# A change to a kernel

A Trainium2 kernel in raw Bass. Each change is traced through the code before it is run; then its result is given, and at the end why.

## The inputs

From the reference program:

~~~python
kernel_name = 'mk_pixart_resid_d1_seqx_r4_2f8f26'
~~~

The reference program's inputs, by name, type and shape:

~~~text
x: float32 [2, 1024, 256]
ctx_1024: float32 [2, 154, 256]
condB_tau: float32 [2]
fside_BxS2_0: float32 [2, 154]
L0_xcond_Wq: float32 [256, 256]
L0_xcond_bq: float32 [256]
L0_xcond_Wk: float32 [256, 256]
L0_xcond_bk: float32 [256]
L0_xcond_Wv: float32 [256, 256]
L0_xcond_bv: float32 [256]
L0_xcond_Wo: float32 [256, 256]
L0_xcond_bo: float32 [256]
L0_ffn_router_w: float32 [256, 8]
L0_ffn_router_b: float32 [8]
L0_ffn_w1: float32 [8, 256, 2048]
L0_ffn_b1: float32 [8, 2048]
L0_ffn_w2: float32 [8, 1024, 256]
L0_ffn_b2: float32 [8, 256]
~~~

## The kernel

This version passes the check below. Parts that the changes do not touch are left out, as marked.

~~~python
from contextlib import ExitStack
import numpy as np
import concourse.bass as bass
from concourse import mybir
ALU = mybir.AluOpType
ACT = mybir.ActivationFunctionType
AX_X = mybir.AxisListType.X
F32 = mybir.dt.float32
BF16 = mybir.dt.bfloat16
I32 = mybir.dt.int32
U32 = mybir.dt.uint32
P = 128
BATCH, SEQ, DIM = 2, 1024, 256
HEADS, HDIM = 16, 16
CTX = 154
CTX_PAD = 160
HEAD_ROWS = 128
REST = CTX - HEAD_ROWS
EXPERTS, HIDDEN = 8, 1024
EPS = 1e-5
SCALE = HDIM ** -0.5
TOKENS = BATCH * SEQ
TILES = TOKENS // P
CHUNK = 512
CHUNKS = TOKENS // CHUNK
CHUNKS_LAST = CHUNKS - 1
TPC = CHUNK // P
KD = DIM // P
GROUPS = HEADS // 4
SLOT_TILES = TOKENS // P + EXPERTS - 1
QUARTERS = 4
HQ = HIDDEN // QUARTERS
KH = HQ // P
HIDDEN_BLOCKS = 2 * KH
BANK = 512
Q_PARTS = (0, 0, 0, 1, 1, 2)
K_PARTS = (0, 1, 2, 0, 1, 0)
SPLIT = len(Q_PARTS) * HDIM
STACK = SPLIT + 3
STACK_T = STACK + 3
HEADS_PER_BANK = BANK // CTX
HALF_BANKS = -(-(HEADS // KD) // HEADS_PER_BANK)
SCORE_BANKS = KD * HALF_BANKS
UNITS_PER_GROUP = 5
UNITS = GROUPS * UNITS_PER_GROUP
EXPERT_W = KD * 2 * HQ + KH * DIM
EARLY_EXPERTS = 2
MAX_AT = ((-1, 20), (0, 1))
UNIT_AT = 3
OUT_PERIOD = 4
TURN_O, NORMALISE, TURN_ON, COPY_ON, PROJECT, RESIDUAL, NORM2, TURN_X2, COPY_X2, ROUTE, LOGITS = 2, 3, 4, 5, 5, 6, 8, 10, 11, 12, 13
STATS1_AT = {2: (-1, 1), 3: (0, 2)}
NORM1_AT = {2: (-1, 5), 3: (0, 6)}
Q_AT = {1: (-1, 2), 2: (-1, 11), 3: (0, 9)}
TURN_X, PROJECT_0, PROJECT_1, LESS_HIGH_0, LESS_HIGH_1, LESS_MID_0, LESS_MID_1 = 0, 2, 4, 5, 6, 8, 9
HALF = HEADS // KD
PAIRS = len(Q_PARTS)
PROBS = 6
WARM_UPS = 20
BUSY_BEFORE_O, BUSY_BEFORE_FIRST, BUSY_BEFORE_RANK = 5, 8, 4
BUSY_BEFORE_REST, BUSY_BEFORE_ROOMS, BUSY_BEFORE_FFN = 6, 3, 18
GATHERS = 4
RING = 3
ROUND_AT = 1.5 * 2.0 ** 30
MAX_TILES = TOKENS // P
ARGMAX_AT = {0: (CHUNKS_LAST, 2), 1: (CHUNKS_LAST, 6)}
RANK_AT = {0: (CHUNKS_LAST, 3), 1: (CHUNKS_LAST, 7)}
PLACE_AT = {0: (CHUNKS_LAST, 4), 1: (CHUNKS_LAST, 8)}
def constants():
    p = np.arange(P)
    parts = {
        "ident": np.eye(P),
        "rest_rows": ((p[:, None] // 32 == np.arange(4)[None, :]) & (p[:, None] % 32 < REST)) * 1.0,
        "upper": (p[:, None] < p[None, :]) * 1.0,
        "minus_lane": np.tile(-p, (P, 1)),
        "first_expert": np.tile(EXPERTS - np.arange(EXPERTS), (P, 1)),
        "room_rounded": np.tile(ROUND_AT + P * p, (P, 1)),
        "token_number": P * np.arange(TILES)[None, :] + p[:, None] + 1,
        "slot_start": np.tile(P * np.arange(SLOT_TILES), (P, 1)),
        "room_start": np.tile(TOKENS * np.arange(EXPERTS), (P, 1)),
        "of_expert": (p[:, None] // MAX_TILES == np.arange(EXPERTS)[None, :]) * 1.0,
        "within_room": P * (p % MAX_TILES)[:, None],
        "one8": np.ones((P, EXPERTS)),
        "spare_row": 1 + TOKENS + np.stack([np.tile(p[:, None], (1, SLOT_TILES)),
                                            P * np.arange(SLOT_TILES)[None, :] + p[:, None]], axis=1).reshape(P, -1),
        "carry": np.tile((np.arange(EXPERTS * TILES) % TILES > 0) * 1.0, (P, 1)),
    }
    at, spans = 0, {}
    for name, a in parts.items():
        spans[name] = (at, at + a.shape[1])
        at += a.shape[1]
    return np.concatenate([np.asarray(a, np.float32) for a in parts.values()], axis=1), spans
CONSTANTS, SPANS = constants()
FIRST_CONSTANTS = SPANS["rest_rows"][1]
def build(nc, x, ctx_t, tau, delta, wq, bq, wk, bk, wv, bv, wo, bo, rw, rb, weights, b1, b2, const, ones, minus_ones, out,
          q_parts, k_parts, d_parts, rows):
    ctx = ExitStack()
    early = ExitStack()
    with ctx:
        def sb(name, shape, dt=F32, stack=ctx):
            return stack.enter_context(nc.sbuf_tensor(name, shape, dt))
        def bank(name):
            return ctx.enter_context(nc.psum_tensor(name, [P, BANK], F32))
        def sem(name):
            return ctx.enter_context(nc.semaphore(name))
        consts = sb("consts", [P, CONSTANTS.shape[1]])
        slot_row = sb("slot_row", [P, 2, SLOT_TILES], U32)
        tile_expert = sb("tile_expert", [1, SLOT_TILES], I32)
        def const_of(name):
            return consts[:, SPANS[name][0]:SPANS[name][1]]
        ident = const_of("ident")
        warm = sb("warm", [P, CHUNK], BF16)
        ident_b = sb("ident_b", [P, P], BF16)[:, :]
        b1_sb = sb("b1_sb", [P, QUARTERS * EXPERTS, HIDDEN_BLOCKS])
        sb("first_experts", [P, EARLY_EXPERTS * EXPERT_W], stack=early)
        q_stack = sb("q_stack", [P, 3, HEADS, CHUNK], BF16, early)
        xn = sb("xn", [P, 2, TPC, DIM], stack=early)
        xn_t = sb("xn_t", [P, KD, CHUNK], stack=early)
        q_split = sb("q_split", [P, 2, KD, 3, CHUNK], BF16, early)
        k_stack = sb("k_stack", [P, BATCH, HEADS, CTX_PAD], BF16, early)
        wq_by_digit = sb("wq_by_digit", [P, KD, DIM], stack=early)
        minus_ident_b = sb("minus_ident_b", [P, P], BF16, early)
        row_max = sb("row_max", [P, 2, KD, TPC, HALF], stack=early)
        max_rest = sb("max_rest", [P, KD, TPC, HALF], stack=early)
        max_split = sb("max_split", [P, KD, TPC, 3, HALF], BF16, early)
        max_t = sb("max_t", [P, KD, CHUNK], BF16, early)
        v_main = sb("v_main", [P, BATCH, HEADS, 32], stack=early)
        v_rest = sb("v_rest", [P, BATCH, GROUPS, 4, 32], stack=early)
        x_sb = sb("x_sb", [P, TILES, DIM], stack=early)
        row_buf = sb("row_buf", [P, TPC, 2 * DIM], stack=early)
        bo_sb = sb("bo_sb", [P, DIM], stack=early)
        wo_sb = sb("wo_sb", [P, KD, DIM], stack=early)
        rw_sb = sb("rw_sb", [P, KD, EXPERTS], stack=early)
        rb_sb = sb("rb_sb", [P, EXPERTS], stack=early)
        bq_sb = sb("bq_sb", [P, KD], stack=early)
        bk_sb = sb("bk_sb", [P, KD], stack=early)
        bv_sb = sb("bv_sb", [P, DIM], stack=early)
        tau_sb = sb("tau_sb", [P, BATCH], stack=early)
        stats1 = sb("stats1", [P, TILES, 6], stack=early)
        mv1 = sb("mv1", [P, TILES, 2], stack=early)
        var1 = sb("var1", [P, TILES], stack=early)
        rstd1 = sb("rstd1", [P, TILES], stack=early)
        stats2 = sb("stats2", [P, TILES, 6], stack=early)
        mv2 = sb("mv2", [P, TILES, 2], stack=early)
        var2 = sb("var2", [P, TILES], stack=early)
        rstd2 = sb("rstd2", [P, TILES], stack=early)
        sigmoid_of = sb("sigmoid_of", [P, 1], stack=early)
        minus_half = sb("minus_half", [P, TPC], stack=early)
        logits = sb("logits", [P, TILES, EXPERTS], stack=early)
        upper_b = sb("upper_b", [P, P], BF16, early)
        ones_b = sb("ones_b", [P, P], BF16, early)
        setup = early.enter_context(ExitStack())
        q_rest = sb("q_rest", [P, KD, CHUNK], stack=setup)
        wq_sb = sb("wq_sb", [P, KD, DIM], stack=setup)
        wk_sb = sb("wk_sb", [P, KD, DIM], stack=setup)
        wk_by_digit = sb("wk_by_digit", [P, KD, DIM], stack=setup)
        wv_sb = sb("wv_sb", [P, KD, DIM], stack=setup)
        v_tmp = sb("v_tmp", [P, BATCH, 2, DIM], stack=setup)
        ctx_sb = sb("ctx_sb", [P, KD, BATCH, CTX_PAD], stack=setup)
        k_full = sb("k_full", [P, BATCH, KD, CTX_PAD], stack=setup)
        k_rest = sb("k_rest", [P, BATCH, KD, CTX_PAD], stack=setup)
        k_split = sb("k_split", [P, BATCH, KD, 3, CTX_PAD], BF16, setup)
        delta_sb = sb("delta_sb", [BATCH, CTX], stack=setup)
        delta_rest = sb("delta_rest", [BATCH, CTX], stack=setup)
        delta_split = sb("delta_split", [BATCH, 3, CTX], BF16, setup)
        setup.close()
        probs = sb("probs", [P, PROBS, CHUNK], stack=early)
        attn_t = sb("attn_t", [P, 2, GROUPS, CHUNK], stack=early)
        inverse = sb("inverse", [P, TPC, HEADS], stack=early)
        attn = sb("attn", [P, TPC, DIM], stack=early)
        attn_nt = sb("attn_nt", [P, TPC, KD, P], stack=early)
        x2n_t = sb("x2n_t", [P, TPC, KD, P], stack=early)
        best = sb("best", [P, TILES], stack=early)
        key = sb("key", [P, TPC, EXPERTS], stack=early)
        onehot_b = sb("onehot_b", [P, TILES, EXPERTS], BF16, early)
        before = sb("before", [P, CHUNKS, EXPERTS], BF16, early)
        chunk_count = sb("chunk_count", [P, EXPERTS], stack=early)
        place = sb("place", [P, TPC, EXPERTS], stack=early)
        slot = sb("slot", [P, TILES], stack=early)
        room = sb("room", [P, TILES], stack=early)
        slot_lane = sb("slot_lane", [P, TILES], stack=early)
        room_hot = sb("room_hot", [P, TILES, P], stack=early)
        token_at = sb("token_at", [P, TILES, P], stack=early)
        first_tokens = sb("first_tokens", [P, P], stack=early)
        room_tokens = sb("room_tokens", [P, P], stack=early)
        rounded = sb("rounded", [P, EXPERTS], stack=early)
        last_slot = sb("last_slot", [P, EXPERTS], stack=early)
        span_of = sb("span_of", [P, 2, EXPERTS], stack=early)
        room_span = sb("room_span", [P, 2], stack=early)
        room_slot = sb("room_slot", [P, 1], stack=early)
# ... lines 191 to 206 left out
        banks = [bank(f"bank{n}") for n in range(8)]
        score_ps, st_ps, o_ps, work_ps = banks[0:2], banks[2:4], banks[4:6], banks[6:8]
        h_ps, y_ps, xin_ps = banks[0:3], banks[3:6], banks[6:8]
        s_ident = sem("s_ident")
# ... lines 211 to 247 left out
        xt_ready = sem("xt_ready")
        xt_copied = sem("xt_copied")
# ... lines 250 to 310 left out
        def stack_slot(c):
            return (c + 2) % 3
        def route_due(c, i, table):
            return [chunk for chunk, at in table.items() if (c, i) == at]
        def out_ps(t):
            n = t % TPC if t >= TILES - TPC else 0
            return (work_ps, score_ps, st_ps, o_ps)[n]
        def slot_used(sem_of, engine, n, j):
            if j < RING:
                back = j + SLOT_TILES - max(i for i in range(SLOT_TILES) if i % RING == j)
            else:
                back = RING
            if not isinstance(n, int) or n >= back:
                engine.wait_ge(sem_of, n - back + 1)
        STEPS = SCORE_BANKS * TPC
        SCHEDULE = [(c, i) for c in range(-1, CHUNKS) for i in range(STEPS)] + [(CHUNKS, 0), (CHUNKS, 1)]
        def due(c, i, step):
            chunk, n = divmod(STEPS * (c - 1) + i - step, STEPS)
            return [TPC * chunk + n // OUT_PERIOD] if 0 <= chunk < CHUNKS - 1 and n in range(0, TPC * OUT_PERIOD, OUT_PERIOD) else []
        def score_bank(c, i):
            return (score_ps + st_ps)[i % 4] if c == 0 else score_ps[i % 2]
        def unit_due(c, i, lag):
            chunk, unit = divmod(STEPS * c + i - UNIT_AT - lag, STEPS)
            return [(chunk, unit)] if 0 <= chunk < CHUNKS and unit < UNITS else []
        def q_due(c, i, step):
            return [chunk for chunk, at in Q_AT.items() if STEPS * c + i == STEPS * at[0] + at[1] + step]
        def ln_due(c, i, table):
            return [chunk for chunk, at in table.items() if (c, i) == at]
        def q_ps(c):
            return o_ps if c == 2 else work_ps
        def max_due(c, i):
            return [(c - at[0], m) for m, at in enumerate(MAX_AT) if i == at[1] and 0 <= c - at[0] < CHUNKS]
        def stack_at(h):
            return KD * (h % HALF) + h // HALF
        def score_step(i):
            bank_of, t = divmod(i, TPC)
            m, n = divmod(bank_of, HALF_BANKS)
            first = HEADS_PER_BANK * n
            return t, m, first, min(HEADS_PER_BANK, HALF - first)
        def by_digit(w, m):
            return w[:, :, P * m:P * (m + 1)].rearrange("p k (h d) -> p k d h", d=HDIM)
        @block.sync
        def _(sp):
            def load_x(c):
                sp.dma_start(x_sb[:, TPC * c:TPC * (c + 1), :],
                             x[CHUNK * c:CHUNK * (c + 1), :].rearrange("(t p) d -> p t d", p=P)).then_inc(s_x[c], 16)
# ... lines 357 to 364 left out
            def q_rows(c, n):
                return q_stack[n:SPLIT:PAIRS, stack_slot(c), :, :]
            def load_first_q(m):
                for n, part in enumerate(Q_PARTS):
                    if part == 0:
                        continue
                    if n == Q_PARTS.index(1):
                        sp.wait_ge(first_mid, m + 1)
                    if n == Q_PARTS.index(2):
                        sp.wait_ge(first_low, m + 1)
                    sp.dma_start(q_rows(0, n)[:, m::KD, :], q_split[:, 0, m, part, :]).then_inc(first_q_loaded[m], 16)
# ... lines 376 to 386 left out
            def load_k(b):
                sp.wait_ge(k_split_done, b + 1)
                for n, part in enumerate(K_PARTS):
                    sp.dma_start(k_stack[n:SPLIT:PAIRS, b, :, 0:CTX], k_split[:, b, :, part, 0:CTX]).then_inc(k_loaded[b], 16)
            def load_d(b):
                src = d_parts[b].rearrange("w (o s) -> w o s", o=1).to_broadcast([3, HEADS, CTX])
                sp.dma_start(k_stack[SPLIT:STACK, b, :, 0:CTX], src).then_inc(k_loaded[b], 16)
            def store_rows(t):
                sp.wait_ge(ln2_done, t + 1)
                sp.dma_start(rows[P * t:P * (t + 1), :], row_buf[:, t % TPC, :]).then_inc(rows_stored[t % TPC], 16)
            def load_experts(q, first, last):
                for e in range(first, last):
                    sp.dma_start(w_sb[:, (q % 2) * EXPERTS + e, :], weights[q, :, e, :]).then_inc(s_quarter[q], 16)
# ... lines 400 to 462 left out
            def power(var, rstd, mv, t0, n, signal):
                pool.tensor_scalar(var[:, t0:t0 + n], mv[:, t0:t0 + n, 1], EPS, None, ALU.add).then_inc(pool_step, 1)
                count[0] += 1
                pool.wait_ge(pool_step, count[0])
                pool.tensor_tensor(rstd[:, t0:t0 + n], var[:, t0:t0 + n], minus_half[:, 0:n],
                                   ALU.pow).then_inc(signal, 1)
            count = [0]
            def power1(c):
                pool.wait_ge(ln1_stats, c + 1)
                if c == 0:
                    pool.wait_ge(pool_ready, 2)
                power(var1, rstd1, mv1, TPC * c, TPC, rstd1_done)
            def add_bo(c):
                pool.wait_ge(ln1_done, c + 1)
                if c == 0:
                    pool.wait_ge(s_bo, 16)
                at = x_sb[:, TPC * c:TPC * (c + 1), :]
                pool.tensor_tensor(at, at, bo_sb[:, :].rearrange("p (o n) -> p o n", o=1).to_broadcast([P, TPC, DIM]),
                                   ALU.add).then_inc(x_biased, 1)
            def power2(t):
                pool.wait_ge(ln2_stats, t + 1)
                power(var2, rstd2, mv2, t, 1, rstd2_done)
            def load_ones(c, signal):
                for row in range(SPLIT, STACK):
                    pool.dma_start(q_stack[row:row + 1, stack_slot(c), :, :],
                                   ones[row - SPLIT:row - SPLIT + 1, :].rearrange("o (h s) -> o h s", s=CHUNK)).then_inc(signal, 16)
            def load_minus_ones():
                for row in range(STACK, STACK_T):
                    pool.dma_start(k_stack[row:row + 1, :, :, :].rearrange("o b h s -> o (b h) s"),
                                   minus_ones[row - STACK:row - STACK + 1, :].rearrange("o (h s) -> o h s", s=CTX_PAD)
                                   ).then_inc(minus_loaded, 16)
# ... lines 494 to 496 left out
            pool.wait_ge(s_v_inputs, 32)
            pool.wait_ge(s_ident, 16)
            pool.wait_ge(pool_ready, 5)
            mask = const_of("rest_rows")
            wide = mask.rearrange("p (o j q) -> p o j q", o=1, q=1).to_broadcast([P, GROUPS, 4, HDIM])
            for b in range(BATCH):
                pool.wait_ge(v_copied, b + 1)
                pool.tensor_tensor(v_main[:, b, :, 0:HDIM], v_tmp[:, b, 0, :].rearrange("p (h d) -> p h d", d=HDIM),
                                   bv_sb[:, :].rearrange("p (h d) -> p h d", d=HDIM), ALU.add).then_inc(v_done, 1)
                pool.tensor_tensor(v_tmp[:, b, 1, :], v_tmp[:, b, 1, :], bv_sb[:, :], ALU.add).then_inc(v_biased, 1)
                pool.wait_ge(v_biased, b + 1)
                pool.tensor_tensor(v_rest[:, b, :, :, 0:HDIM],
                                   v_tmp[:, b, 1, :].rearrange("p (g j d) -> p g j d", g=GROUPS, j=4), wide,
                                   ALU.mult).then_inc(v_done, 1)
                pool.tensor_copy(v_rest[:, b, :, :, HDIM],
                                 mask.rearrange("p (o j) -> p o j", o=1).to_broadcast([P, GROUPS, 4])).then_inc(v_done, 1)
            pool.memset(v_main[:, :, :, HDIM:HDIM + 1], 1.0).then_inc(v_done, 1)
            def split_k1(out, *ins):
                pool.wait_ge(k1_step, split_k1.done)
                split_k1.done += 1
                if len(ins) == 1:
                    return pool.tensor_copy(out, ins[0])
                return pool.tensor_tensor(out, ins[0], ins[1], ALU.subtract)
            split_k1.done = 0
            k1 = [k_split[:, 1, :, part, :] for part in range(3)]
            pool.wait_ge(k_full_done, KD)
            split_k1(k1[0], k_full[:, 1, :, :]).then_inc(k1_step, 1)
            split_k1(k_rest[:, 1, :, :], k_full[:, 1, :, :], k1[0]).then_inc(k1_step, 1)
            split_k1(k1[1], k_rest[:, 1, :, :]).then_inc(k1_step, 1)
            split_k1(k1[2], k_rest[:, 1, :, :], k1[1]).then_inc(k_split_done, 1)
            for c, i in SCHEDULE:
                for t in due(c, i, RESIDUAL):
                    power2(t)
                for chunk in ln_due(c, i, STATS1_AT):
                    power1(chunk)
                if (c, i) == (-1, 3):
                    load_minus_ones()
                    load_ones(1, ones_loaded)
                    load_ones(2, ones_loaded)
                if (c, i) == (-1, 9):
                    add_bo(0)
                    add_bo(1)
                if (c, i) == (0, 8):
                    add_bo(2)
                if (c, i) == (0, 14):
                    add_bo(3)
            for t in range(TILES - TPC, TILES):
                power2(t)
            pool.wait_ge(routed, 2)
            pool.wait_ge(zeros_stored, 16)
            for n in range(TPC):
                pool.wait_ge(rows_stored[n], 16 * CHUNKS)
            def gather(j):
                if j >= GATHERS:
                    pool.wait_ge(xin_ready, j - GATHERS + 1)
                    pool.wait_ge(y_started, j - GATHERS + 1)
                pool.indirect_dma_start(slot_in[:, j % GATHERS, :], None, rows,
                                        bass.IndirectOffsetOnAxis(slot_row[:, 0, j:j + 1], 0)).then_inc(gathered[j % GATHERS], 16)
            for j in range(GATHERS):
                gather(j)
            pool.wait_ge(s_biases, 32)
            for j in range(SLOT_TILES):
                expert = pool.value_load(tile_expert[0:1, j:j + 1], min_val=0, max_val=EXPERTS - 1)
                pool.wait_ge(gathered[j % GATHERS], 16 * (j // GATHERS + 1))
                pool.tensor_tensor(y_acc[:, j, :], slot_in[:, j % GATHERS, DIM:2 * DIM],
                                   b2_sb[:, bass.ds(expert, 1), :].rearrange("p o n -> p (o n)"),
                                   ALU.add).then_inc(y_started, 1)
                if j + GATHERS < SLOT_TILES:
                    gather(j + GATHERS)
            for j in range(SLOT_TILES):
                pool.wait_ge(y_added, SLOT_TILES * (QUARTERS - 1) + j + 1)
                pool.indirect_dma_start(out, bass.IndirectOffsetOnAxis(slot_row[:, 1, j:j + 1], 0), y_acc[:, j, :],
                                        None).then_inc(s_out, 16)
            pool.wait_ge(s_out, 16 * SLOT_TILES)
        @block.tensor
        def _(pe):
            def keep_busy(n, ps):
                for _ in range(n):
                    pe.matmul(ps[:, :], warm[:, 0:P], warm[:, :], start=True, stop=True)
            pe.wait_ge(warm_ready, 1)
            keep_busy(WARM_UPS, st_ps[0])
            def turn_x(c):
                pe.wait_ge(ln1_done, c + 1)
                if c == 1:
                    pe.wait_ge(q_rest_done, KD)
                if c == 2:
                    pe.wait_ge(k_full_done, KD)
                if c == 3:
                    pe.wait_ge(q_low, KD)
                    pe.wait_ge(mt_copied, KD)
                for k in range(KD):
                    for t in range(TPC):
                        ins = pe.transpose(q_ps(c)[k][:, P * t:P * (t + 1)], xn[:, c % 2, t, P * k:P * (k + 1)], ident)
                    ins.then_inc(xt_ready, 1)
            def project_q(c, m):
                pe.wait_ge(xt_copied, KD * (c + 1))
                if c == 0:
                    pe.wait_ge(wq_ready, KD)
                for k in range(KD):
                    ins = pe.matmul(q_ps(c)[m][:, :], wq_by_digit[:, k, P * m:P * (m + 1)], xn_t[:, k, :],
                                    start=(k == 0), stop=(k == KD - 1))
                ins.then_inc(q_ready, 1)
            def less(c, m, part):
                if part == 0:
                    pe.wait_ge(q_high, KD * c + m + 1)
                    pe.wait_ge(minus_ready, 1)
                else:
                    pe.wait_ge(q_mid, KD * (c - 1) + m + 1)
                pe.matmul(q_ps(c)[m][:, :], minus_ident_b[:, :], q_split[:, c % 2, m, part, :], start=False, stop=True,
                          skip_group_check=True).then_inc(q_less, 1)
            def scores(c, i):
                n = STEPS * c + i
                if n == 0:
                    pe.wait_ge(pool_ready, 5)
                    pe.wait_ge(ones_first, 48)
                if c == 1 and i == 0:
                    pe.wait_ge(ones_loaded, 96)
                if i == 0 and c in (0, 2):
                    pe.wait_ge(k_loaded[c // 2], 16 * (PAIRS + 1))
                if c == 0 and i % (TPC * HALF_BANKS) == 0:
                    pe.wait_ge(first_q_loaded[i // (TPC * HALF_BANKS)], 16 * PAIRS)
                if c > 0 and i == 0:
                    pe.wait_ge(q_loaded[c], 16 * PAIRS)
                if n == 2:
                    pe.wait_ge(v_copied, BATCH)
                if c == 0 and n >= 4:
                    pe.wait_ge(max_done, n - 3)
                if c > 0:
                    pe.wait_ge(max_done, n - 1)
                t, m, first, heads = score_step(i)
                for n in range(heads):
                    at = KD * (first + n) + m
                    ins = pe.matmul(score_bank(c, i)[:, CTX * n:CTX * (n + 1)],
                                    q_stack[0:STACK, stack_slot(c), at, P * t:P * (t + 1)],
                                    k_stack[0:STACK, c // 2, at, 0:CTX], start=True, stop=True)
                ins.then_inc(score_ready, 1)
            def turn_max(c, m):
                pe.wait_ge(max_parts, KD * c + m + 1)
                pe.wait_ge(ident_ready, 1)
                phase = c + MAX_AT[m][0]
                if KD * c + m > 0:
                    pe.wait_ge(mt_copied, KD * c + m)
                pe.wait_ge(q_low, KD * (CHUNKS - 1 if c >= 1 else 1))
                if m == 0 and phase >= 1:
                    pe.wait_ge(on_copied, TPC * phase)
                    pe.wait_ge(x2t_copied, TPC * phase - 1)
                if m == 1 and phase >= 2:
                    pe.wait_ge(x2t_copied, TPC * (phase - 1))
                turned = work_ps[1][0:3 * HALF, 0:CHUNK // 2].bitcast(BF16)
                for t in range(TPC):
                    ins = pe.transpose(turned[:, P * t:P * (t + 1)],
                                       max_split[:, m, t, :, :].rearrange("p w h -> p (w h)"), ident_b)
                ins.then_inc(mt_ready, 1)
            def scores_t(c, u):
                n = UNITS * c + u
                if n == 0:
                    pe.wait_ge(v_done, 3 * BATCH + 1)
                    pe.wait_ge(minus_loaded, 48)
                if u % (UNITS // KD) == 0:
                    pe.wait_ge(max_loaded[u // (UNITS // KD)], 16 * (c + 1))
                if n >= 2:
                    pe.wait_ge(probs_ready, n - 1)
                g, j = u // UNITS_PER_GROUP, u % UNITS_PER_GROUP - 1
                if j < 0:
                    for j in range(4):
                        ins = pe.matmul(st_ps[n % 2][32 * j:32 * j + 32, :],
                                        k_stack[0:STACK_T, c // 2, stack_at(4 * g + j), HEAD_ROWS:CTX_PAD],
                                        q_stack[0:STACK_T, stack_slot(c), stack_at(4 * g + j), :], start=True, stop=True)
                else:
                    ins = pe.matmul(st_ps[n % 2][:, :], k_stack[0:STACK_T, c // 2, stack_at(4 * g + j), 0:HEAD_ROWS],
                                    q_stack[0:STACK_T, stack_slot(c), stack_at(4 * g + j), :], start=True, stop=True)
                ins.then_inc(st_ready, 1)
            def values_rest(c, g):
                group = GROUPS * c + g
                pe.wait_ge(probs_ready, UNITS_PER_GROUP * group + 1)
                if group == 0:
                    pe.wait_ge(q_low, KD * 2)
                if group >= 2:
                    pe.wait_ge(o_copied, group - 1)
                pe.matmul(o_ps[group % 2][:, :], v_rest[:, c // 2, g, :, :].rearrange("p j n -> p (j n)"),
                          probs[:, UNITS_PER_GROUP * group % PROBS, :], start=True, stop=False,
                          skip_group_check=True).then_inc(pv_done, 1)
            def values(c, g):
                group = GROUPS * c + g
                n = UNITS_PER_GROUP * group + 1
                pe.wait_ge(probs_ready, n + 4)
                for j in range(4):
                    pe.matmul(o_ps[group % 2][32 * j:32 * j + 32, :], v_main[:, c // 2, 4 * g + j, :],
                              probs[:, (n + j) % PROBS, :], start=False, stop=True,
                              skip_group_check=True).then_inc(pv_done, 1)
            def rank(c, ps):
                pe.wait_ge(onehot_done, c + 1)
                pe.wait_ge(before_done, c + 1)
                if c == 0:
                    pe.wait_ge(max_done, STEPS * CHUNKS)
                if c == 1:
                    pe.wait_ge(rank_read, 1)
                if c == 2:
                    pe.wait_ge(on_ready, TILES)
                def all_tiles(ap, n):
                    return ap.rearrange("p (o e) -> p o e", o=1).to_broadcast([P, n, EXPERTS])
                ranks = ps[:, 0:TPC * EXPERTS]
                if c == CHUNKS - 1:
                    totals = ps[:, TPC * EXPERTS:(TPC + 1) * EXPERTS]
                    pe.matmul(totals, ones_b[:, :], before[:, c, :], start=True, stop=False)
                    for t in range(TPC):
                        pe.matmul(totals, ones_b[:, :], onehot_b[:, TPC * c + t, :], start=False, stop=(t == TPC - 1))
                pe.matmul(ranks, upper_b[:, :], onehot_b[:, TPC * c:TPC * (c + 1), :].rearrange("p t e -> p (t e)"),
                          start=True, stop=False)
                for t in range(TPC - 1):
                    pe.matmul(ranks[:, EXPERTS * (t + 1):].rearrange("p (t e) -> p t e", e=EXPERTS), ones_b[:, :],
                              all_tiles(onehot_b[:, TPC * c + t, :], TPC - 1 - t), start=False, stop=False)
                pe.matmul(ranks.rearrange("p (t e) -> p t e", e=EXPERTS), ones_b[:, :], all_tiles(before[:, c, :], TPC),
                          start=False, stop=True).then_inc(rank_ready, 1)
            def collect(first, last, ps, signal):
                for t in range(first, last):
                    pe.wait_ge(hots_done, t + 1)
                    ins = pe.matmul(ps[:, 0:P], room_hot[:, t, :], token_at[:, t, :], start=(t == first), stop=(t == last - 1))
                ins.then_inc(signal, 1)
            def turn_o(t):
                c = t // TPC
                pe.wait_ge(o_copied, GROUPS * (c + 1))
                if t > 0 and t % TPC == 0:
                    pe.wait_ge(logits_done, t)
                elif t > 0 and c < CHUNKS - 1:
                    pe.wait_ge(x2_done, t)
                if c == CHUNKS - 1:
                    pe.wait_ge(rank_read, CHUNKS - 2)
                    pe.wait_ge(max_done, STEPS * CHUNKS)
                    pe.wait_ge(probs_ready, UNITS * CHUNKS)
                pe.wait_ge(q_low, KD * (CHUNKS - 1))
                for g in range(GROUPS):
                    ins = pe.transpose(out_ps(t)[0][:, P * g:P * (g + 1)],
                                       attn_t[:, c % 2, g, P * (t % TPC):P * (t % TPC + 1)], ident)
                ins.then_inc(o_turned, 1)
            def turn_on(t):
                pe.wait_ge(on_ready, t + 1)
                if t > 0 and t % TPC == 0:
                    pe.wait_ge(x2t_copied, t)
                elif t % TPC >= 2 and t < TILES - TPC:
                    pe.wait_ge(x2t_copied, t - 1)
                pe.wait_ge(mt_copied, min(KD * (t // TPC + 2), KD * CHUNKS))
                for k in range(KD):
                    ins = pe.transpose(out_ps(t)[1][:, P * k:P * (k + 1)], attn[:, t % TPC, P * k:P * (k + 1)], ident)
                ins.then_inc(on_turned, 1)
            def project_out(t):
                pe.wait_ge(on_copied, t + 1)
                if t % TPC >= 2 and t < TILES - TPC:
                    pe.wait_ge(logits_done, t - 1)
                if t == TILES - 1:
                    pe.wait_ge(rank_read, CHUNKS - 1)
                if t == 0:
                    pe.wait_ge(s_out_weights, 48)
                for k in range(KD):
                    ins = pe.matmul(out_ps(t)[0][:, 0:DIM], attn_nt[:, t % TPC, k, :], wo_sb[:, k, :],
                                    start=(k == 0), stop=(k == KD - 1))
                ins.then_inc(proj_ready, 1)
            def turn_x2(t):
                pe.wait_ge(ln2_done, t + 1)
                if t % TPC == TPC - 1:
                    pe.wait_ge(mt_copied, min(KD * (t // TPC + 2) + 1, KD * CHUNKS))
                if t % TPC < TPC - 1 and t < TILES - TPC:
                    pe.wait_ge(on_copied, t + 2)
                if t == TILES - 1:
                    pe.wait_ge(first_copied, 1)
                for k in range(KD):
                    ins = pe.transpose(out_ps(t)[1][:, P * k:P * (k + 1)], row_buf[:, t % TPC, P * k:P * (k + 1)], ident)
                ins.then_inc(x2t_ready, 1)
            def route(t):
                pe.wait_ge(x2t_copied, t + 1)
                if t % TPC < TPC - 2 and t < TILES - TPC:
                    pe.wait_ge(on_ready, t + 3)
                elif t < TILES - TPC:
                    pe.wait_ge(x2_done, TPC * (t // TPC + 1))
                    pe.wait_ge(logits_done, t)
                else:
                    pe.wait_ge(x2_done, t + 1)
                for k in range(KD):
                    ins = pe.matmul(out_ps(t)[0][:, 0:EXPERTS], x2n_t[:, t % TPC, k, :], rw_sb[:, k, :],
                                    start=(k == 0), stop=(k == KD - 1))
                ins.then_inc(logits_ready, 1)
            def project_k(b, ps):
                for m in range(KD):
                    for k in range(KD):
                        ins = pe.matmul(ps[m][:, 0:CTX_PAD], wk_by_digit[:, k, P * m:P * (m + 1)], ctx_sb[:, k, b, :],
                                        start=(k == 0), stop=(k == KD - 1))
                    ins.then_inc(k_ready, 1)
            pe.wait_ge(s_ident, 16)
            turn_x(0)
            pe.wait_ge(wk_ready, KD)
            project_k(0, score_ps)
            for m in range(KD):
                project_q(0, m)
            project_k(1, o_ps)
            pe.wait_ge(s_v_inputs, 32)
            for b in range(BATCH):
                for k in range(KD):
                    ins = pe.matmul(st_ps[b][:, 0:DIM], ctx_sb[:, k, b, 0:HEAD_ROWS], wv_sb[:, k, :],
                                    start=(k == 0), stop=(k == KD - 1))
                for j in range(4):
                    for k in range(KD):
                        ins = pe.matmul(st_ps[b][32 * j:32 * j + 32, DIM:2 * DIM], ctx_sb[:, k, b, HEAD_ROWS:CTX_PAD],
                                        wv_sb[:, k, :], start=(k == 0), stop=(k == KD - 1))
                ins.then_inc(v_ready, 1)
            pe.wait_ge(k_split_done, 1)
            for c, i in SCHEDULE:
                for at, do in ((TURN_X, turn_x), (PROJECT_0, lambda chunk: project_q(chunk, 0)),
                               (PROJECT_1, lambda chunk: project_q(chunk, 1)),
                               (LESS_HIGH_0, lambda chunk: less(chunk, 0, 0)), (LESS_HIGH_1, lambda chunk: less(chunk, 1, 0)),
                               (LESS_MID_0, lambda chunk: less(chunk, 0, 1)), (LESS_MID_1, lambda chunk: less(chunk, 1, 1))):
                    for chunk in q_due(c, i, at):
                        do(chunk)
                if c + 1 < CHUNKS:
                    scores(c + 1, i)
                for chunk, unit in unit_due(c, i, 0):
                    scores_t(chunk, unit)
                for chunk, unit in unit_due(c, i, 1):
                    if unit % UNITS_PER_GROUP == 0:
                        values_rest(chunk, unit // UNITS_PER_GROUP)
                    if unit % UNITS_PER_GROUP == UNITS_PER_GROUP - 1:
                        values(chunk, unit // UNITS_PER_GROUP)
                for chunk in route_due(c, i, RANK_AT):
                    rank(chunk, score_ps[0])
                for chunk, m in max_due(c, i):
                    turn_max(chunk, m)
                for at, step in ((ROUTE, route), (TURN_O, turn_o), (PROJECT, project_out), (TURN_X2, turn_x2),
                                 (TURN_ON, turn_on)):
                    for t in due(c, i, at):
                        step(t)
            pe.wait_ge(max_done, STEPS * CHUNKS)
            pe.wait_ge(rank_read, CHUNKS - 2)
            keep_busy(BUSY_BEFORE_O, score_ps[1])
            for step in (turn_o, turn_on):
                for t in range(TILES - TPC, TILES):
                    step(t)
            for t in range(TILES - TPC, TILES):
                if t == TILES - 1:
                    rank(CHUNKS - 2, out_ps(t)[0])
                project_out(t)
            pe.wait_ge(on_copied, TILES)
            keep_busy(BUSY_BEFORE_FIRST, score_ps[1])
            collect(0, TILES - TPC, out_ps(TILES - 1)[1], first_ready)
            for step in (turn_x2, route):
                for t in range(TILES - TPC, TILES):
                    step(t)
            keep_busy(BUSY_BEFORE_RANK, o_ps[1])
            rank(CHUNKS - 1, score_ps[0])
            keep_busy(BUSY_BEFORE_REST, o_ps[1])
            collect(TILES - TPC, TILES, work_ps[1], rest_ready)
            keep_busy(BUSY_BEFORE_ROOMS, o_ps[1])
            pe.wait_ge(rooms_done, 2)
            pe.matmul(st_ps[0][:, 0:SLOT_TILES], room_tokens[:, :], room_to_slot[:, :], start=True,
                      stop=True).then_inc(info_ready, 1)
            keep_busy(BUSY_BEFORE_FFN, o_ps[1])
            experts = [None] * SLOT_TILES
            def load_expert(j):
                experts[j] = pe.value_load(tile_expert[0:1, j:j + 1], min_val=0, max_val=EXPERTS - 1)
            def turn_in(j):
                pe.wait_ge(gathered[j % GATHERS], 16 * (j // GATHERS + 1))
                if j >= 2:
                    pe.wait_ge(xin_copied, j - 1)
                for k in range(KD):
                    ins = pe.transpose(xin_ps[j % 2][:, P * k:P * (k + 1)], slot_in[:, j % GATHERS, P * k:P * (k + 1)], ident)
                ins.then_inc(xin_ready, 1)
            def up(n, j):
                slot_used(biased, pe, n, j)
                pe.wait_ge(w1_moved, n + 1)
                for m in range(HIDDEN_BLOCKS):
                    for k in range(KD):
                        ins = pe.matmul(h_ps[j % RING][:, P * m:P * (m + 1)], w1_now[:, j % RING, k, P * m:P * (m + 1)],
                                        slot_xt[:, j, k, :], start=(k == 0), stop=(k == KD - 1))
                ins.then_inc(h_ready, 1)
            def down(n, j, buffer):
                slot_used(y_added, pe, n, j)
                pe.wait_ge(u_ready, n + 1)
                for k in range(KH):
                    at = KD * 2 * HQ + k * DIM
                    ins = pe.matmul(y_ps[j % RING][:, 0:DIM], act_ut[:, j % RING, k, :],
                                    w_sb[:, bass.ds(buffer + experts[j], 1), at:at + DIM].rearrange("p o n -> p (o n)"),
                                    start=(k == 0), stop=(k == KH - 1))
                ins.then_inc(y_ready, 1)
            pe.wait_ge(routed, 2)
            load_expert(0)
            turn_in(0)
            turn_in(1)
            for j in range(SLOT_TILES):
                pe.wait_ge(xin_copied, j + 1)
                up(j, j)
                if j + 1 < SLOT_TILES:
                    load_expert(j + 1)
                if j + 2 < SLOT_TILES:
                    turn_in(j + 2)
                if j >= 2:
                    down(j - 2, j - 2, 0)
            with pe.Fori(1, QUARTERS, 1) as q:
                buffer = pe.snap((q % 2) * EXPERTS)
                other = pe.snap(((q + 1) % 2) * EXPERTS)
                for j in range(SLOT_TILES):
                    n = SLOT_TILES * q + j
                    up(n, j)
                    down(n - 2, (j - 2) % SLOT_TILES, buffer if j >= 2 else other)
            n = SLOT_TILES * QUARTERS
            for back in (2, 1):
                down(n - back, SLOT_TILES - back, ((QUARTERS - 1) % 2) * EXPERTS)
        @block.scalar
        def _(act):
            def copy_xt(c):
                for k in range(KD):
                    act.wait_ge(xt_ready, KD * c + k + 1)
                    if c >= 1 and k == 0:
                        act.wait_ge(q_ready, KD * c)
                    act.activation(xn_t[:, k, :], q_ps(c)[k][:, :], ACT.Copy).then_inc(xt_copied, 1)
            def q_part(c, m, part):
                return act.activation(q_split[:, c % 2, m, part, :], q_ps(c)[m][:, :], ACT.Identity, bias=bq_sb[:, m:m + 1])
            def q_highs(c, m):
                act.wait_ge(q_ready, KD * c + m + 1)
                if c == 0:
                    act.wait_ge(s_q_bias, 16)
                if c == 2:
                    act.wait_ge(first_q_loaded[m], 16 * PAIRS)
                if c == 3:
                    act.wait_ge(q_loaded[1], 16 * PAIRS)
                q_part(c, m, 0).then_inc(q_high, 1)
            def q_mids(c, m):
                act.wait_ge(q_less, 2 * KD * (c - 1) + m + 1)
                q_part(c, m, 1).then_inc(q_mid, 1)
            def q_lows(c, m):
                act.wait_ge(q_less, 2 * KD * (c - 1) + KD + m + 1)
                q_part(c, m, 2).then_inc(q_low, 1)
            def load_first_high(m, pairs):
                act.wait_ge(q_high, m + 1)
                for n, part in enumerate(Q_PARTS):
                    if n in pairs:
                        act.dma_start(q_stack[n:SPLIT:PAIRS, stack_slot(0), m::KD, :],
                                      q_split[:, 0, m, 0, :]).then_inc(first_q_loaded[m], 16)
            def copy_max(c, m):
                act.wait_ge(mt_ready, KD * c + m + 1)
                if c >= 1:
                    act.wait_ge(max_loaded[m], 16 * c)
                act.activation(max_t[0:3 * HALF, m, :], work_ps[1][0:3 * HALF, 0:CHUNK // 2].bitcast(BF16),
                               ACT.Copy).then_inc(mt_copied, 1)
            def load_max(c, m):
                act.wait_ge(mt_copied, KD * c + m + 1)
                act.dma_start(q_stack[STACK:STACK_T, stack_slot(c), m::KD, :],
                              max_t[0:3 * HALF, m, :]).then_inc(max_loaded[m], 16)
            def exps(c, u):
                n = UNITS * c + u
                act.wait_ge(st_ready, n + 1)
                if n >= PROBS:
                    act.wait_ge(pv_done, n - PROBS + 1)
                act.activation(probs[:, n % PROBS, :], st_ps[n % 2][:, :], ACT.Exp, scale=SCALE).then_inc(probs_ready, 1)
            def copy_o(c, g):
                group = GROUPS * c + g
                act.wait_ge(pv_done, UNITS_PER_GROUP * (group + 1))
                if c >= 2:
                    act.wait_ge(o_turned, TPC * (c - 1))
                act.activation(attn_t[:, c % 2, g, :], o_ps[group % 2][:, :], ACT.Copy).then_inc(o_copied, 1)
            def copy_on(t):
                act.wait_ge(on_turned, t + 1)
                if t >= TPC:
                    act.wait_ge(proj_ready, t - TPC + 1)
                act.activation(attn_nt[:, t % TPC, :, :].rearrange("p k n -> p (k n)"), out_ps(t)[1][:, 0:DIM],
                               ACT.Copy).then_inc(on_copied, 1)
            def copy_x2(t):
                act.wait_ge(x2t_ready, t + 1)
                if t >= TPC:
                    act.wait_ge(logits_ready, t - TPC + 1)
                act.activation(x2n_t[:, t % TPC, :, :].rearrange("p k n -> p (k n)"), out_ps(t)[1][:, 0:DIM],
                               ACT.Copy).then_inc(x2t_copied, 1)
# ... lines 966 to 1011 left out
            def copy_in(j):
                act.wait_ge(xin_ready, j + 1)
                act.activation(slot_xt[:, j, :, :].rearrange("p k n -> p (k n)"), xin_ps[j % 2][:, 0:DIM],
                               ACT.Copy).then_inc(xin_copied, 1)
            def move_w1(n, j, buffer):
                slot_used(h_ready, act, n, j)
                act.activation(w1_now[:, j % RING, :, :].rearrange("p k n -> p (k n)"),
                               w_sb[:, bass.ds(buffer + experts[j], 1), 0:KD * 2 * HQ].rearrange("p o n -> p (o n)"),
                               ACT.Copy).then_inc(w1_moved, 1)
            def gates(n, j):
                slot_used(u_ready, act, n, j)
                act.wait_ge(biased, n + 1)
                act.activation(gate[:, j % RING, :, :], hidden[:, j % RING, KH:2 * KH, :], ACT.Sigmoid).then_inc(gate_ready, 1)
            def load_expert(j):
                experts[j] = act.value_load(tile_expert[0:1, j:j + 1], min_val=0, max_val=EXPERTS - 1)
# ... lines 1027 to 1055 left out
        def _(dve):
            count = [0]
            def step(ins):
                ins.then_inc(dve_step, 1)
                count[0] += 1
            def settle():
                dve.wait_ge(dve_step, count[0])
            def split3(full, rest, high, mid, low, signal):
                settle()
                step(dve.tensor_copy(high, full))
                settle()
                step(dve.tensor_tensor(rest, full, high, ALU.subtract))
                settle()
                step(dve.tensor_copy(mid, rest))
                settle()
                dve.tensor_tensor(low, rest, mid, ALU.subtract).then_inc(signal, 1)
            def stats1_of(c):
                dve.wait_ge(s_x[c], 16)
                for t in range(TPC * c, TPC * (c + 1)):
                    step(dve.bn_stats(stats1[:, t, :], x_sb[:, t, :]))
                settle()
                for t in range(TPC * c, TPC * (c + 1)):
                    ins = dve.bn_aggr(mv1[:, t, :], stats1[:, t, :])
                ins.then_inc(ln1_stats, 1)
            def norm1(c):
                dve.wait_ge(rstd1_done, c + 1)
                if c >= 2:
                    dve.wait_ge(xt_ready, KD * (c - 1))
                for t in range(TPC):
                    n = TPC * c + t
                    ins = dve.tensor_scalar(xn[:, c % 2, t, :], x_sb[:, n, :], mv1[:, n, 0:1], rstd1[:, n:n + 1],
                                            ALU.subtract, ALU.mult)
                ins.then_inc(ln1_done, 1)
            def rest_of_first_q(m):
                dve.wait_ge(q_high, m + 1)
                dve.scalar_tensor_tensor(q_rest[:, m, :], work_ps[m][:, :], bq_sb[:, m:m + 1], q_split[:, 0, m, 0, :],
                                         ALU.add, ALU.subtract).then_inc(q_rest_done, 1)
                dve.wait_ge(q_rest_done, m + 1)
                dve.tensor_copy(q_split[:, 0, m, 1, :], q_rest[:, m, :]).then_inc(first_mid, 1)
                dve.wait_ge(first_mid, m + 1)
                dve.tensor_tensor(q_split[:, 0, m, 2, :], q_rest[:, m, :], q_split[:, 0, m, 1, :],
                                  ALU.subtract).then_inc(first_low, 1)
# ... lines 1098 to 1106 left out
            def split_k0():
                split3(k_full[:, 0, :, :], k_rest[:, 0, :, :], k_split[:, 0, :, 0, :], k_split[:, 0, :, 1, :],
                       k_split[:, 0, :, 2, :], k_split_done)
# ... lines 1110 to 1113 left out
            dve.wait_ge(s_k_bias, 32)
            scale_k(0, score_ps)
            split_k0()
            dve.wait_ge(s_q_bias, 16)
# ... lines 1118 to 1122 left out
            norm1(1)
            scale_k(1, o_ps)
            dve.wait_ge(s_ident, 16)
            dve.tensor_scalar(minus_ident_b[:, :], ident, -1.0, None, ALU.mult).then_inc(minus_ready, 1)
# ... lines 1127 to 1132 left out
            def maxes(c, i):
                n = STEPS * c + i
                t, m, first, k = score_step(i)
                dve.wait_ge(score_ready, n + 1)
                dve.tensor_reduce(row_max[:, c % 2, m, t, first:first + k],
                                  score_bank(c, i)[:, 0:k * CTX].rearrange("p (h s) -> p h s", s=CTX), AX_X,
                                  ALU.max).then_inc(max_done, 1)
            def split_max(c, m):
                dve.wait_ge(max_done, STEPS * c + STEPS // KD * (m + 1))
                if c >= 1:
                    dve.wait_ge(mt_ready, KD * (c - 1) + m + 1)
                split3(row_max[:, c % 2, m, :, :], max_rest[:, m, :, :], max_split[:, m, :, 0, :], max_split[:, m, :, 1, :],
                       max_split[:, m, :, 2, :], max_parts)
# ... lines 1146 to 1165 left out
            def stats2_of(t):
                dve.wait_ge(x2_done, t + 1)
                step(dve.bn_stats(stats2[:, t, :], row_buf[:, t % TPC, DIM:2 * DIM]))
                settle()
                dve.bn_aggr(mv2[:, t, :], stats2[:, t, :]).then_inc(ln2_stats, 1)
            def norm2(t):
                dve.wait_ge(rstd2_done, t + 1)
                dve.tensor_scalar(row_buf[:, t % TPC, 0:DIM], row_buf[:, t % TPC, DIM:2 * DIM], mv2[:, t, 0:1],
                                  rstd2[:, t:t + 1], ALU.subtract, ALU.mult).then_inc(ln2_done, 1)
            def logits_of(t):
                dve.wait_ge(logits_ready, t + 1)
                if t == 0:
                    dve.wait_ge(s_out_weights, 48)
                dve.tensor_tensor(logits[:, t, :], out_ps(t)[0][:, 0:EXPERTS], rb_sb[:, :], ALU.add).then_inc(logits_done, 1)
            def wide_e(ap):
                return ap.rearrange("p (t o) -> p t o", o=1).to_broadcast([P, TPC, EXPERTS])
            def row_e(ap):
                return ap.rearrange("p (o e) -> p o e", o=1).to_broadcast([P, TPC, EXPERTS])
# ... lines 1184 to 1196 left out
            def count_before(c):
                dve.wait_ge(onehot_done, c)
                step(dve.tensor_reduce(chunk_count[:, :], onehot_b[:, TPC * (c - 1):TPC * c, :].rearrange("p t e -> p e t"),
                                       AX_X, ALU.add))
                settle()
                if c == 1:
                    dve.wait_ge(before_done, 1)
                dve.tensor_tensor(before[:, c, :], before[:, c - 1, :], chunk_count[:, :], ALU.add).then_inc(before_done, 1)
# ... lines 1205 to 1215 left out
            def hots_of(c):
                settle()
                for t in range(TPC * c, TPC * (c + 1)):
                    dve.tensor_scalar(room_hot[:, t, :], const_of("room_rounded"), room[:, t:t + 1], None, ALU.is_equal)
                    dve.tensor_scalar(token_at[:, t, :], const_of("minus_lane"), slot_lane[:, t:t + 1],
                                      const_of("token_number")[:, t:t + 1], ALU.is_equal, ALU.mult).then_inc(hots_done, 1)
            for c, i in SCHEDULE:
# ... lines 1223 to 1234 left out
                for chunk in route_due(c, i, PLACE_AT):
                    place_of(chunk, score_ps[0])
                    hots_of(chunk)
                for chunk in ln_due(c, i, STATS1_AT):
# ... lines 1239 to 1255 left out
            argmax(CHUNKS - 1)
            place_of(CHUNKS - 1, score_ps[0])
            hots_of(CHUNKS - 1)
            totals = score_ps[0][:, TPC * EXPERTS:(TPC + 1) * EXPERTS]
            step(dve.tensor_scalar(rounded[:, :], totals, (P - 1) / 2, ROUND_AT, ALU.add, ALU.add))
            settle()
# ... lines 1262 to 1291 left out
            def both(ap):
                return ap.rearrange("p (o j) -> p o j", o=1).to_broadcast([P, 2, SLOT_TILES])
# ... lines 1294 to 1303 left out
            def bias(n, j, first):
                slot_used(u_ready, dve, n, j)
                dve.wait_ge(h_ready, n + 1)
                b1_now = b1_sb[:, bass.ds(first + experts[j], 1), :].rearrange("p o (m n) -> p (o m) n", n=1)
                dve.tensor_tensor(hidden[:, j % RING, :, :], h_ps[j % RING][:, :].rearrange("p (m n) -> p m n", n=P),
                                  b1_now.to_broadcast([P, HIDDEN_BLOCKS, P]), ALU.add).then_inc(biased, 1)
            def gated(n, j):
                slot_used(y_ready, dve, n, j)
                dve.wait_ge(gate_ready, n + 1)
                dve.tensor_tensor(act_ut[:, j % RING, :, :], hidden[:, j % RING, 0:KH, :], gate[:, j % RING, :, :],
                                  ALU.mult).then_inc(u_ready, 1)
            def add_y(n, j):
                dve.wait_ge(y_ready, n + 1)
                if isinstance(n, int) and n < SLOT_TILES:
                    dve.wait_ge(y_started, j + 1)
                dve.tensor_tensor(y_acc[:, j, :], y_ps[j % RING][:, 0:DIM], y_acc[:, j, :], ALU.add).then_inc(y_added, 1)
# ... lines 1320 to 1343 left out
def kernel(**inputs):
# ... lines 1345 to 1351 left out
    arrays = {
# ... lines 1353 to 1366 left out
        "minus_ones": np.tile(np.where(np.arange(CTX_PAD) < CTX, -1.0, 0.0).astype(mybir.dt.np(BF16)),
# ... lines 1368 to 1371 left out
    for name, value in arrays.items():
        value = np.ascontiguousarray(value)
        feeds[f"in_{name}_dram"] = value
        args.append(nc.dram_tensor(f"in_{name}_dram", value.shape, mybir.dt.from_np(value.dtype), kind="ExternalInput").ap())
    args.append(nc.dram_tensor("out_dram", (TOKENS + P * SLOT_TILES, DIM), F32, kind="ExternalOutput").ap())
    args.append(nc.dram_tensor("q_parts", (CHUNKS, DIM, 3, CHUNK), BF16).ap())
    args.append(nc.dram_tensor("k_parts", (BATCH, DIM, 3, CTX_PAD), BF16).ap())
    args.append(nc.dram_tensor("d_parts", (BATCH, 3, CTX), BF16).ap())
    args.append(nc.dram_tensor("rows", (TOKENS + P, 2 * DIM), F32).ap())
# ... lines 1381 to 1384 left out
~~~

## The check

Each version is built for the chip and then run in the instruction-level simulator with its race detector on. The run must end, and the outputs must be finite and agree with the reference within bounds. A version can fail by a data race, a semaphore race, a deadlock, NaN or inf, wrong values, a read of memory that it has not written, or a refusal by the build. The simulator fills memory that was never written with NaN and refuses most reads of bytes that still belong to an earlier tile.

## Change 1, to the kernel above

~~~diff
--- before.py
+++ after.py
@@ -57,6 +57,7 @@
 PAIRS = len(Q_PARTS)
 PROBS = 6
 WARM_UPS = 20
+BUSY_BEFORE_SCORES, BUSY_FROM = 14, 4
 BUSY_BEFORE_O, BUSY_BEFORE_FIRST, BUSY_BEFORE_RANK = 5, 8, 4
 BUSY_BEFORE_REST, BUSY_BEFORE_ROOMS, BUSY_BEFORE_FFN = 6, 3, 18
 GATHERS = 4
@@ -624,6 +625,8 @@
                 if c > 0:
                     pe.wait_ge(max_done, n - 1)
                 t, m, first, heads = score_step(i)
+                if c == 0 and i >= BUSY_FROM:
+                    keep_busy(1, score_bank(c, i))
                 for n in range(heads):
                     at = KD * (first + n) + m
                     ins = pe.matmul(score_bank(c, i)[:, CTX * n:CTX * (n + 1)],
@@ -799,6 +802,7 @@
                                         wv_sb[:, k, :], start=(k == 0), stop=(k == KD - 1))
                 ins.then_inc(v_ready, 1)
             pe.wait_ge(k_split_done, 1)
+            keep_busy(BUSY_BEFORE_SCORES, score_ps[1])
             for c, i in SCHEDULE:
                 for at, do in ((TURN_X, turn_x), (PROJECT_0, lambda chunk: project_q(chunk, 0)),
                                (PROJECT_1, lambda chunk: project_q(chunk, 1)),
~~~

### Trace

1. The hunks.
- Hunk 1: two module constants, `BUSY_BEFORE_SCORES = 14` and `BUSY_FROM = 4`.
- Hunk 2: in `scores`, for `c == 0` and `i >= 4`, one `keep_busy` matmul into the whole of `score_bank(c, i)`, ahead of that step's head matmuls. It touches banks 0 to 3 and reads `warm`.
- Hunk 3: 14 `keep_busy` matmuls into `score_ps[1]` (bank 1), between `pe.wait_ge(k_split_done, 1)` and the SCHEDULE loop.

No semaphore is added or dropped.

2. Names and operands. `keep_busy` is defined in the tensor block ahead of `scores`; `BUSY_BEFORE_SCORES, BUSY_FROM = 14, 4` unpacks two values. The matmul is `warm[:, 0:P]` against `warm[:, :]`, bf16, K=128, 512 output columns: exactly one 2 KiB fp32 bank, the limit that the Trainium skill's PSUM page sets. `warm` is allocated on `ctx`, not on `early` or `setup`, so its bytes are not handed on. The first PE wait is `pe.wait_ge(warm_ready, 1)`, which also covers the new reads. The write of `warm` is in omitted lines, but the `WARM_UPS` matmuls already read the same bytes.

3. Sizes. `HEADS_PER_BANK` = 512 // 154 = 3, `HALF_BANKS` = 3, `SCORE_BANKS` = 6, `STEPS` = 24. SCHEDULE starts at c = -1 and calls `scores(c + 1, i)`, so the new branch runs for i = 4 to 23 of the c = -1 phase: 20 extra matmuls.

4. Hunk 3: can bank 1 still be under a read? The earlier writer is `project_k(0, score_ps)` at m=1, on PE itself. The reader is `scale_k(0, score_ps)` on DVE, whose body is left out. After it comes `split_k0`, whose `split3` opens with `settle()`, copies `k_full[:, 0, :, :]` (both m), and signals `k_split_done` from its last subtract. Those results derive from the bank reads. Could the Pool increment meet the wait instead? Pool first waits `k_full_done` at KD, and `turn_x(2)` waits on the same value before writing `o_ps`, so it counts the `scale_k(1, o_ps)` results; that call comes after `split_k0` in DVE's FIFO stream. Either way the bank 1 reads are behind the wait. Before the change, `scores(0, 1)` overwrote the same bank relying on that same event; the line that closes this is `pe.wait_ge(k_split_done, 1)`, directly above the new call.

5. Other accesses to bank 1 in that window. `scale_k(1)` reads `o_ps`, the v projection uses `st_ps`, q work uses `work_ps`. `maxes(0, 1)` reads bank 1 only after `score_ready` reaches 2, which `scores(0, 1)` raises after the 14 matmuls. MATMULs complete in program order on PE.

6. Hunk 2, trip i=4: bank is `(score_ps + st_ps)[0]`. Its previous reader is `maxes(0, 0)`, the first `max_done` increment. `if c == 0 and n >= 4: pe.wait_ge(max_done, n - 3)` waits for 1. Is the new write before or after it? It stands after `t, m, first, heads = score_step(i)`, below all the waits, so the read is finished.
Trip i=14: bank 2 (`st_ps[0]`), previous reader `maxes(0, 10)` is increment 11; the wait is 11.
Trip i=23: bank 3, previous reader `maxes(0, 19)` is increment 20; the wait is 20. Equal on every trip. Only `maxes` in the printed code increments `max_done`.

7. Could the v projection in `st_ps` still be unread? `if n == 2: pe.wait_ge(v_copied, BATCH)` passed two steps before i=4 on the same queue.

8. Accumulation bits. `keep_busy` uses start=True, stop=True: it clears the bank's bits, overwrites, and leaves no open group. Each head matmul also has start=True, so it overwrites rather than adds; heads use disjoint columns and none accumulates. At heads=3 columns 0 to 461 are replaced, at heads=2 columns 0 to 307. Does anything read the leftover warm columns? `maxes` reads `0:k * CTX` with the same count k. Later `scores_t` writes all 512 columns with start=True. Nothing stale is consumed.

9. Row tiles: the PSUM page warns of different row tiles writing one bank. The new matmuls have K=128 and the scores K=99 from partition 0; 99 rows need all four 32-row groups, so both use the full row span.

10. Progress and names: the added instructions carry no wait and no increment, so every count stays as it was. The inner `for n in range(heads)` shadows n only after the waits are built.

11. Weighing. No fault was found. The riskiest access is the 14-matmul overwrite of bank 1 against the unseen `scale_k` read, closed by `pe.wait_ge(k_split_done, 1)`; next is the per-step overwrite, closed by the `max_done` wait at n - 3. The forecast is a pass.

Verdict before the run: it passes the check (chance of passing: 94 in 100).

### Result

The version passed the check. It also gave the right result on a Trainium2 chip.

## Why change 1 passed

A near version failed with a data race:

~~~text
PsumBankConflict: PSUM bank conflict (core 0): Activation READ(bank5) and the earlier PE WRITE(bank5) both use PSUM bank 5, partitions 0-31, and nothing orders them: the earlier instruction is PE instruction #142 and engine Activation is only synchronized with PE instructions through #134.
Prior Instruction I-1131 :  PE Matmult out=[dt.float32@bank5_set:[[512, 128], [1, 512]]] in=[dt.bfloat16@warm_set:[[512, 128], [1, 512]], dt.bfloat16@warm_set:[[512, 128], [1, 128]]] start_tensor_calc=True stop_tensor_calc=True tile_size=(128, 128) tile_position=(0, 0) 
[cut]
~~~

From that version to this one:

~~~diff
--- before.py
+++ after.py
@@ -626,4 +626,6 @@
                     pe.wait_ge(max_done, n - 1)
                 t, m, first, heads = score_step(i)
+                if c == 0 and i >= BUSY_FROM:
+                    keep_busy(1, score_bank(c, i))
                 for n in range(heads):
                     at = KD * (first + n) + m
@@ -811,6 +813,4 @@
                 if c + 1 < CHUNKS:
                     scores(c + 1, i)
-                if c == -1 and i >= BUSY_FROM:
-                    keep_busy(1, o_ps[1])
                 for chunk, unit in unit_due(c, i, 0):
                     scores_t(chunk, unit)
~~~

The easiest place to break is the filler matmul's bank: `keep_busy(1, score_bank(c, i))` overwrites a whole bank from PE. It stands below `if c == 0 and n >= 4:` with `pe.wait_ge(max_done, n - 3)`, so the DVE read of that bank four steps earlier is finished (i=4 waits 1, i=23 waits 20). The head matmuls then rewrite every column that `maxes` reads, and only their `score_ready` releases it.

The near version instead ran `keep_busy(1, o_ps[1])`, bank 5, after `scores`, with no wait of its own for a reader of that bank. `q_ps(2)` is `o_ps`, and `turn_x(2)` is due at c=-1, i=11.

Counting PE matmuls and transposes from the printed code, including the 14 fillers, makes #134 the last transpose of `turn_x(2)` and #142 the filler at i=12. The unnamed Activation read is therefore likely `copy_xt(2)`, k=1, which waits only on `xt_ready`. By the same count the filler at i=11 is #138, equally unordered, and could overwrite the transposed data (the message does not name it).

The rule comes from the message and from the skill's PSUM page: two engines on one bank and quadrant need an ordering.

The trace in hindsight. The forecast was right. Step 6 decided it: bank and wait agree on every trip (i=4, bank 0, wait 1; i=14, bank 2, wait 11; i=23, bank 3, wait 20). Step 8 adds that the 462 or 308 columns read are rewritten first. Recounted and holding: 24 steps, 20 added matmuls, 99 stack rows. Step 4 rested partly on the omitted `scale_k`, and step 2 on the omitted write of `warm`; the run settles both for the simulator. The trace did not compare the choice of bank with `o_ps`, which the near run shows to be the live risk.

To carry over. When filler matmuls are added to keep TensorE busy, list every reader of the bank they overwrite and check that a wait ahead of the filler covers that reader's last access, and that real data is rewritten before its next read.
